# A change to a kernel

A Trainium2 kernel in raw Bass. Each change is traced through the code before it is run; then its result is given, and at the end why.

## The inputs

From the reference program:

~~~python
kernel_name = 'mk_conv_preact_d2_conv_nhwc256_9af07e'
~~~

The reference program's inputs, by name, type and shape:

~~~text
x: float32 [16, 112, 112, 256]
L0_conv_kernel: float32 [3, 3, 256, 1]
L1_conv_ca_w1: float32 [16, 256]
L1_conv_ca_w2: float32 [256, 16]
L1_conv_lsa_w: float32 [7, 7, 2, 1]
L1_conv_A: float32 [1, 16]
L1_conv_d_w: float32 [1, 1]
L1_conv_d_b: float32 [1]
L1_conv_B_w: float32 [16, 1]
L1_conv_B_b: float32 [16]
L1_conv_C_w: float32 [16, 1]
L1_conv_C_b: float32 [16]
L1_conv_bn_gamma: float32 [256]
L1_conv_bn_beta: float32 [256]
~~~

## The kernel

This version passes the check below. Parts that the changes do not touch are left out, as marked.

~~~python
import concourse.bass as bass
from concourse import mybir
from contextlib import ExitStack
def binary_conv_then_gated_ssm_block(
    nc: bass.Bass,
    x_d: bass.AP,
    conv_k_d: bass.AP,
    w1_d: bass.AP,
    w2_d: bass.AP,
    lsa_d: bass.AP,
    A_d: bass.AP,
    d_w_d: bass.AP,
# ... lines 13 to 20 left out
):
# ... lines 22 to 26 left out
    AX = mybir.AxisListType.X
    P = 128
    NB, H, W, C = x_d.shape
    HW = H * W
    NJ = C // P
    GS = C // 32
    RS = 16
    NS = H // RS
    SP = RS * W
    NT = SP // P
    TG = NT // 2
    TP = TG * P
    RT = TP // W
    HB = RT // 2 * W
    NTILE = NS * NJ * 2
    H2 = H // 2
    HP, WP = H2 + 2, W + 2
    PACK = 64.0
    HALF = (PACK + 1) / 2
    ROUND = 1.5 * 2 ** 23 * PACK
# ... lines 47 to 51 left out
    NPQ = HW // P
    TC = 1024
    NQB = -(-NT // 4)
    EPS = 1e-5
    assert HB * 2 == TP and NT % 2 == 0 and NB % GI == 0
    x1_d = nc.dram_tensor("x1_scratch", (NB, NJ, P, HW), fp32, kind="Internal").ap()
    feat_d = nc.dram_tensor("feat_scratch", (2, NB, HW), fp32, kind="Internal").ap()
    ssm_d = nc.dram_tensor("ssm_scratch", (NGRP, 3, GI, HW), fp32, kind="Internal").ap()
    y_d = nc.dram_tensor("y_scratch", (NGRP, 2 * GI, HW), fp32, kind="Internal").ap()
    bands_d = nc.dram_tensor("bands_scratch", (H, KS * 2 * H), fp32, kind="Internal").ap()
    gate_d = nc.dram_tensor("gate_scratch", (3, NB, HW), bf16, kind="Internal").ap()
    ctx = ExitStack()
    with ctx:
        def sb(name, shape, dt=fp32):
            return ctx.enter_context(nc.sbuf_tensor(name, shape, dt))
        def pb(name, shape, dt=fp32):
            return ctx.enter_context(nc.psum_tensor(name, shape, dt))
# ... lines 69 to 74 stand in the diff
        xc = [sb(f"xc{b}", [P, NJ, SP]) for b in range(2)]
        xg = [xc[b // 2][:, :, :].rearrange("p j n -> p (j n)")[:, b % 2 * SP:(b % 2 + 1) * SP].rearrange(
# ... lines 77 to 79 left out
        signs_raw = sb("signs", [P, NJ * HP * WP], bf16)
        signs = signs_raw[:, :].rearrange("p (j h w) -> p j h w", j=NJ, h=HP)
        border = sb("border", [P, NJ])
        hsum = sb("hsum", [P, SP])
        squares = hsum[:, 0:SP // 2].bitcast(bf16)
        SQ = TP // 4
        srow = [hsum[:, SP // 2 + b * 2 * SQ:SP // 2 + (b + 1) * 2 * SQ].rearrange("p (a n) -> p a n", a=2)
                for b in range(2)]
        scratch = sb("scratch", [P, 4 * TP], fp16)
        packed, low_p = ([scratch[:, (2 * k + b) * TP:(2 * k + b + 1) * TP] for b in range(2)] for k in range(2))
# ... lines 90 to 94 left out
        groups = sb("groups", [P, P])
# ... lines 96 to 98 left out
        w1 = sb("w1", [P, NJ, NRED])
        w2 = sb("w2", [NRED, C])
# ... lines 101 to 109 stand in the diff
        hid = sb("hid", [NRED, 1])
        cur = sb("cur", [P, 2, NJ])
# ... lines 112 to 114 left out
        pmax = sb("pmax", [P, 2 * NS * TG])
        pmax_rows = sb("pmax_rows", [2 * NS * TG, P])
# ... lines 117 to 120 left out
        turn = bank[0:2]
        tile_ps = bank[2]
        max_ps = [bank[3][:, 0:512], bank[3][:, 512:1024]]
        grp_ps = tile_ps[:, 1008:1008 + NJ]
        st_ps = tile_ps[:, 1000:1000 + 2 * NJ]
        hid_ps = tile_ps[0:NRED, 960:962]
        gate_ps = tile_ps[:, 980:980 + NJ]
        x_strips = x_d.rearrange("b h w c -> b (h w) c")
# ... lines 129 to 131 left out
        NU = H2 // RT
        assert NU == NS and NTILE == 4 * NU and NU >= 4
# ... lines 134 to 143 stand in the diff
        class Steps:
            def __init__(self, eng, done, base):
# ... lines 146 to 167 left out
        x_in = [sem(f"x_in{b}") for b in range(3)]
        turned = sem("turned")
        evacuated = sem("evacuated")
        xsum_made = sem("xsum_made")
        grp_made = sem("grp_made")
        mean_steps = sem("mean_steps")
        sign_steps = sem("sign_steps")
        signs_made = sem("signs_made")
# ... lines 176 to 179 left out
        squared = sem("squared")
        stored = [[sem(f"stored{u}_{j}") for j in range(NJ)] for u in range(NU)]
# ... lines 182 to 191 left out
        gexp_in = sem("gexp_in")
# ... lines 193 to 205 left out
        SIGN_STEPS = 2 * NJ + NJ * NU
        ST1, ST2, ST3, ST5, ST6 = 7, 6, 8, 1, 6
        ST_STEPS = ST1 + ST2 + ST3 + ST5 + ST6
        NP = 2 * NU
        NRED_STEPS = 2 * NP
# ... lines 211 to 233 stand in the diff
                def load_next_g(i, c):
                    sp.wait_ge(maxed, i * NP + c - 3)
                    sp.wait_ge(summed, i * NP + c - 3)
                    load_g(i, c)
# ... lines 238 to 244 stand in the diff
                                 srow[s % 2][0:P:32, :, :]).then_inc(sum_out[s % 2], 16)
                def max_out(i):
# ... lines 247 to 249 left out
                for dst, src in ((kraw, conv_k_d), (w1, w1_d), (w2, w2_d), (gammas, gamma_d), (betas, beta_d)):
                    sp.dma_start(dst[:], src).then_inc(params_in, 16)
                for p in range(3):
                    load_x(0, p)
                sp.dma_start(lsa[:, :], lsa_d.broadcast_to([H, KS * KS * 2])).then_inc(lsa_in, 16)
                for p in range(3, NP):
                    load_next_x(0, p)
# ... lines 257 to 265 left out
                def image(i):
                    more, channels = i + 1 < NB, i >= 1
                    if more:
                        sp.wait_ge(turned, i * NTILE + NTILE)
                        for p in range(3):
                            load_x(i + 1, p)
# ... lines 272 to 274 left out
                    if channels:
                        for u in range(NU):
                            for j in range(NJ):
                                sp.wait_ge(stored[u][j], i * 16)
                        if i == 1:
                            sp.wait_ge(bands_out, 16)
                        if i >= 2:
                            sp.wait_ge(maxed, (i - 1) * NP)
                            sp.wait_ge(summed, (i - 1) * NP)
                        for c in range(4):
                            load_g(i - 1, c)
# ... lines 286 to 301 stand in the diff
                        sums_out(i - 1, 4)
                for i in range(NB):
# ... lines 304 to 310 left out
                for u in range(NU):
                    for j in range(NJ):
                        sp.wait_ge(stored[u][j], 16 * NB)
                sp.wait_ge(feats_out, 16 * NB + 1)
                for b in range(2):
                    sp.wait_ge(sum_out[b], NB * 16 * turns(b, 2, NS) + 1)
            @block.gpsimd
            def _(pool):
# ... lines 319 to 322 left out
                steps(nc.gpsimd.memset(groups[:, :], 1.0))
                view = groups[:, :].rearrange("p (g c) -> p g c", c=GS)
                steps(nc.gpsimd.affine_select(out=view, in_=view, compare_op=ALU.is_ge, fill=0.0,
                                              base=0, pattern=[[-GS, P // GS], [0, GS]], channel_multiplier=1))
                steps(nc.gpsimd.affine_select(out=view, in_=view, compare_op=ALU.is_ge, fill=0.0,
                                              base=GS - 1, pattern=[[GS, P // GS], [0, GS]], channel_multiplier=-1))
# ... lines 329 to 335 left out
            @block.scalar
            def _(act):
# ... lines 338 to 350 stand in the diff
                def pack(i, k, first):
                    u, j = divmod(k, NJ)
                    act.wait_ge(convolved, i * (NU * NJ) + k + 1)
                    if not (first and k < 2):
                        act.wait_ge(added, i * NTILE + 2 * k - 2)
                    nc.scalar.activation(packed[k % 2].rearrange("p (b n) -> p b n", b=2),
                                         banks(turn[k % 2], HB), ACT.Identity, bias=border[:, j:j + 1],
                                         accum_out=packsum_p[:, j, u:u + 1]).then_inc(unpack_in, 1)
                def square(i, u, j, first):
# ... lines 360 to 367 stand in the diff
                    nc.scalar.activation(st[:, 6, :], st[:, 5, :], ACT.Ln).then_inc(ln_made, 1)
# ... lines 369 to 373 left out
                def gate_exp(i):
                    act.wait_ge(gexp_in, i + 1)
                    nc.scalar.activation(st[:, 12, :], st[:, 11, :], ACT.Exp).then_inc(gexp_made, 1)
                def apply_gate(i, c, resident=False):
# ... lines 378 to 380 left out
                    if resident and c >= 4:
                        act.wait_ge(maxed, i * NP + c - 3)
                        act.wait_ge(summed, i * NP + c - 3)
                    if not resident:
                        act.wait_ge(g_in[b], i * (16 * turns(b, 4, NP)) + 16 * (c // 4 + 1))
                    for j in range(NJ):
                        src = xt[:, j, c * TP:(c + 1) * TP] if resident else xg[b][:, j, :]
                        ins = nc.scalar.activation(xg[b][:, j, :], src, ACT.Identity, bias=gbias[:, j:j + 1],
# ... lines 389 to 394 left out
                def average(i, c):
                    s, b = c // 2, c // 2 % 2
                    act.wait_ge(summed, i * NP + c + 1)
                    if c % 2 == 0:
# ... lines 399 to 416 stand in the diff
                        if h == 1 and i >= 2:
# ... lines 418 to 420 left out
                        if h == 0 and channels:
# ... lines 422 to 424 left out
                        if h == 1 and channels:
                            gate_exp(i - 1)
                        if h >= 3 and channels:
# ... lines 428 to 434 stand in the diff
                        average(i - 1, 9)
                    evacuate_next(2)
                    evacuate_next(3)
# ... lines 438 to 448 stand in the diff
                        apply_gate(i - 1, 13)
# ... lines 450 to 458 left out
                for c in range(NP):
# ... lines 460 to 462 left out
                average(NB - 1, NP - 1)
                max_rows(NB - 1)
            @block.vector
            def _(dve):
# ... lines 467 to 469 left out
                steps(nc.vector.tensor_scalar(kval[:, :, :], kraw[:, :, :], 0.0, 4.0, ALU.is_ge, ALU.mult))
                steps(nc.vector.tensor_scalar(kval[:, :, :], kval[:, :, :], -2.0, None, ALU.add))
                steps(nc.vector.tensor_reduce(border[:, :], kval[:, :, :], AX, ALU.add))
# ... lines 473 to 478 left out
                for dh in range(KS):
                    for m in range(2 * KS):
# ... lines 481 to 485 left out
                        else:
                            dve.wait_ge(band_steps, n - 2 * KS + 1)
                            ins = nc.vector.scalar_tensor_tensor(
                                bands0[:, dw, k, :], shifts[:, dh:dh + H], lsa[:, at:at + 1], bands0[:, dw, k, :],
                                ALU.mult, ALU.add)
# ... lines 491 to 523 stand in the diff
                    base = i * (3 * NU * NJ) + 3 * k
                    dve.wait_ge(unpack_in, i * (NU * NJ) + k + 1)
                    nc.vector.tensor_scalar(low_p[b], packed[b], ROUND, ROUND, ALU.add, ALU.subtract
                                            ).then_inc(unpack_steps, 1)
                    dve.wait_ge(unpack_steps, base + 1)
                    nc.vector.tensor_tensor(packed[b], packed[b], low_p[b], ALU.subtract).then_inc(unpack_steps, 1)
                    nc.vector.tensor_scalar(low_p[b], low_p[b], 1.0 / PACK, 0.0, ALU.mult, ALU.add,
# ... lines 531 to 537 stand in the diff
                m1, e2, d, var, rs, t, xmean = (st[:, k, :] for k in (2, 3, 4, 5, 7, 8, 10))
                def image_sums(i):
                    steps = Steps(dve, st_steps, i * ST_STEPS)
# ... lines 541 to 551 stand in the diff
                    steps(nc.vector.tensor_reduce(st[:, 1, :], x1sq_p[:, :, :], AX, ALU.add))
                    dve.sem_inc(sums_made, 1)
                    assert steps.n == ST1
                def image_variance(i):
                    steps = Steps(dve, st_steps, i * ST_STEPS + ST1)
                    dve.wait_ge(st_made, i + 1)
                    steps(nc.vector.tensor_scalar(m1, st_ps[:, 0:NJ], 1.0 / (GS * HW), None, ALU.mult))
                    steps(nc.vector.tensor_scalar(e2, st_ps[:, NJ:2 * NJ], 1.0 / (GS * HW), None, ALU.mult))
                    steps(nc.vector.tensor_tensor(d, m1, xmean, ALU.subtract))
                    steps(nc.vector.tensor_tensor(d, d, d, ALU.mult))
                    steps(nc.vector.tensor_tensor(var, e2, d, ALU.subtract))
                    steps(nc.vector.tensor_scalar(var, var, 0.0, EPS, ALU.max, ALU.add))
                    dve.sem_inc(var_made, 1)
                    assert steps.n == ST2
                def attention_inputs(i):
# ... lines 567 to 570 left out
                    steps(nc.vector.tensor_scalar(t, t, -0.5, 1.5, ALU.mult, ALU.add))
                    steps(nc.vector.tensor_tensor(rs, rs, t, ALU.mult))
                    steps(nc.vector.scalar_tensor_tensor(t, st[:, 0, :], 1.0 / HW, m1, ALU.mult, ALU.subtract))
# ... lines 574 to 578 left out
                def gate_argument(i):
# ... lines 580 to 582 left out
                    dve.sem_inc(gexp_in, 1)
                    assert steps.n == ST5
                def image_gate(i):
                    steps = Steps(dve, st_steps, i * ST_STEPS + ST1 + ST2 + ST3 + ST5)
                    dve.wait_ge(gexp_made, i + 1)
                    steps(nc.vector.tensor_scalar(st[:, 13, :], st[:, 12, :], 1.0, None, ALU.add))
# ... lines 589 to 596 left out
                def max_halves(i, c):
                    dve.wait_ge(gated, i * NP + c + 1)
# ... lines 599 to 602 left out
                def reduce_blocks(i, c):
# ... lines 604 to 606 left out
                    for q in range(2):
                        t0, t1 = 4 * q, min(4 * q + 4, TG)
                        dve.wait_ge(max_turned, i * NRED_STEPS + 2 * c + q + 1)
                        nc.vector.tensor_reduce(pmax[:, c * TG + t0:c * TG + t1],
                                                max_ps[q][:, 0:(t1 - t0) * P].rearrange("p (t c) -> p t c", c=P),
                                                AX, ALU.max).then_inc(reduced, 1)
                sums_of_x(0)
                mean_of_x(0)
                for h in range(4):
                    make_signs(0, h // 2, h % 2)
                def image(i):
                    more, channels = i + 1 < NB, i >= 1
                    for h in range(NP):
                        u, j = divmod(h, NJ)
                        if u + 2 < NU:
                            make_signs(i, u + 2, j)
                        if h >= 4 and channels:
                            max_halves(i - 1, h - 4)
                        if h >= 5 and channels:
# ... lines 626 to 629 left out
                        if h == 0 and channels:
                            gate_argument(i - 1)
                        if h == 1 and channels:
                            image_gate(i - 1)
# ... lines 634 to 644 stand in the diff
                        max_halves(i - 1, 11)
                        max_halves(i - 1, 12)
                    attention_inputs(i)
                    if channels:
# ... lines 649 to 658 left out
                for c in range(NP):
                    if c + 1 < NP:
                        max_halves(NB - 1, c + 1)
                    reduce_blocks(NB - 1, c)
            @block.tensor
            def _(pe):
# ... lines 665 to 675 stand in the diff
                    for t in range(TG):
                        ins = nc.tensor.transpose(turned_ps(n)[:, t * P:(t + 1) * P],
                                                  xin[b][:, t, j * P:(j + 1) * P], ident[:, :])
# ... lines 679 to 689 stand in the diff
                    pe.wait_ge(fc_in_made, i + 1)
                    for j in range(NJ):
# ... lines 692 to 699 left out
                def channel_sums(i, c):
                    pe.wait_ge(gated, i * NP + c + 1)
# ... lines 702 to 707 left out
                def blocks_back(i, c):
                    pe.wait_ge(maxed, i * NP + c + 1)
                    if c == 0 and i >= 1:
                        pe.wait_ge(rows_made, i)
                    for q in range(2):
                        if c >= 1:
                            pe.wait_ge(reduced, i * NRED_STEPS + 2 * c + q - 1)
                        for t in range(4 * q, min(4 * q + 4, TG)):
# ... lines 716 to 719 left out
                for n in range(NTILE):
                    turn_tile(0, n, n == 0)
# ... lines 722 to 726 left out
                def channels_late(i, c):
                    pe.wait_ge(averaged, i * NP + c)
                    channel_sums(i, c)
                    blocks_back(i, c)
                def image(i):
# ... lines 732 to 749 stand in the diff
                                r = u * RT + b * (RT // 2) + dh
                                moving = signs[:, j, r:r + RT // 2, dw:dw + W]
                                ins = nc.tensor.matmul(turn[h % 2][:, b * 512:b * 512 + HB], taps[:, j, t, :],
                                                       moving, start=t == 0, stop=t == 8)
                        ins.then_inc(convolved, 1)
                        if h == 0:
# ... lines 756 to 758 left out
                            if channels:
                                hidden(i - 1)
                        if h == 1:
                            if channels:
                                gate(i - 1)
                            if i >= 2:
                                channels_late(i - 2, NP - 1)
                        if h == 3 and i >= 2:
                            max_rows(i - 2)
                        if h >= 5 and channels:
# ... lines 769 to 779 stand in the diff
                        turn_next(1)
                    if channels:
                        channels_late(i - 1, 9)
                    turn_next(2)
# ... lines 784 to 794 stand in the diff
                    channels_late(NB - 2, c)
                max_rows(NB - 2)
                hidden(NB - 1)
                gate(NB - 1)
                for c in range(NP):
                    pe.wait_ge(averaged, (NB - 1) * NP + (c if c >= 9 else c - 1))
# ... lines 801 to 804 left out
        NQ = HW // KP
# ... lines 806 to 814 left out
        NROW = 3
        rows = [stage[:, (4 + k) * TC:(5 + k) * TC] for k in range(NROW)]
# ... lines 817 to 819 left out
        WQ = W + KS - 1
        GW = GI * W
        signs32 = signs_raw[0:H, :].bitcast(fp32)
        fpad = [signs32[:, k * NB * WQ:(k + 1) * NB * WQ].rearrange("p (b w) -> p b w", w=WQ) for k in range(2)]
        s_out = signs32[:, 2 * NB * WQ:2 * NB * WQ + NB * W]
# ... lines 825 to 829 left out
        chunks = [(k, g, c0, min(TC, HW - c0)) for k, g in enumerate(order) for c0 in range(0, HW, TC)]
# ... lines 831 to 863 left out
        IB = max(1, 512 // W)
# ... lines 865 to 867 left out
        with nc.Block() as block:
            @block.sync
            def _(sp):
# ... lines 871 to 874 left out
                def load_rows(n):
# ... lines 876 to 879 left out
                    sp.dma_start(rows[b][0:KR, 0:w],
# ... lines 881 to 893 left out
                def load_y(k):
                    done = (k + 1) * NCG
                    for b in range(2):
                        sp.wait_ge(y_out[b], 16 * turns(b, 2, done))
                    if k >= 1:
                        sp.wait_ge(split_made, k)
                    for q in range(2):
                        sp.dma_start(y_in[q].rearrange("h (b w) -> h b w", w=W),
                                     y_d[order[k], q * GI:(q + 1) * GI, :].rearrange("b (h w) -> h b w", w=W)
                                     ).then_inc(y_back, 16)
                def store_gates(k):
                    g = order[k]
                    sp.wait_ge(split_made, k + 1)
                    for q in range(3):
                        sp.dma_start(gate_d[q, g * GI:(g + 1) * GI, :].rearrange("b (h w) -> h b w", w=W),
                                     split[:, q, :].rearrange("h (b w) -> h b w", w=W)).then_inc(gates_out, 16)
# ... lines 910 to 912 left out
                for k in range(2):
                    sp.dma_start(fpad[k][:, :, PAD:PAD + W],
                                 feat_d[k, :, :].rearrange("b (h w) -> h b w", w=W)).then_inc(conv_in, 16)
# ... lines 916 to 940 left out
            def _(act):
# ... lines 942 to 948 left out
                for b in range(NSB):
                    k = min(IB, NB - b * IB)
                    ins = nc.scalar.activation(s_out[:, b * IB * W:(b * IB + k) * W],
                                               s_bank[b // 2][0:H, (b % 2) * 512:(b % 2) * 512 + k * W],
# ... lines 953 to 977 left out
            def _(dve):
# ... lines 979 to 981 left out
                nc.vector.tensor_reduce(states[:, :], ident[:, :].rearrange("p (s i) -> p i s", i=GI), AX, ALU.add
# ... lines 983 to 993 left out
                steps(nc.vector.tensor_scalar(z_px, m_px, dcol[:, 0:1], dcol[:, 1:2], ALU.mult, ALU.add))
                steps(nc.vector.scalar_tensor_tensor(e_px, z_px, -1.0, z_px, ALU.mult, ALU.min))
                dve.wait_ge(delta_act, 1)
                steps(nc.vector.tensor_scalar(u_px, e_px, 1.0, None, ALU.add))
                steps(nc.vector.scalar_tensor_tensor(e_px, u_px, -1.0, e_px, ALU.add, ALU.subtract))
                dve.wait_ge(delta_act, 2)
                steps(nc.vector.tensor_tensor(l_px, l_px, e_px, ALU.subtract))
                steps(nc.vector.scalar_tensor_tensor(l_px, z_px, 0.0, l_px, ALU.max, ALU.add))
                steps(nc.vector.tensor_tensor(u_px, l_px, m_px, ALU.mult))
                steps(nc.vector.tensor_tensor(e_px, u_px, m_px, ALU.mult))
                def scan(n):
# ... lines 1005 to 1011 left out
                    nc.vector.tensor_tensor_scan(hs[n % 2][:, 0:w], decay[n % ND][:, 0:w], dx_ps[n % 2][0:R, 0:w],
                                                 0.0 if c0 == 0 else hs[(n - 1) % 2][:, TC - 1:TC],
                                                 ALU.mult, ALU.add).then_inc(scanned, 1)
                YS = 7
                def join_y(k):
# ... lines 1017 to 1019 left out
                    y0 = y_in[0].rearrange("h (b w) -> h b w", w=W)
# ... lines 1021 to 1125 left out
        with nc.Block() as block:
            @block.sync
            def _(sp):
# ... lines 1129 to 1131 left out
                def step(it, more):
                    for n in range(NN):
                        if n < NS or more:
# ... lines 1135 to 1148 left out
            def _(act):
                act.sem_inc(squared3, Q3)
                with act.Fori(0, NIT) as it:
                    for n in range(NN):
                        for j in range(NJ):
                            act.wait_ge(u_made3, it * (2 * NN) + 2 * n + j + 1 + U3)
                            u = xc[n % 2][:, j, :]
                            nc.scalar.activation(u, u, ACT.Square,
# ... lines 1157 to 1162 left out
            def _(dve):
                dve.sem_inc(u_made3, U3)
                with dve.Fori(0, NIT) as it:
                    for n in range(NN):
# ... lines 1167 to 1172 left out
                        for j in range(NJ):
                            dve.wait_ge(squared3, it * (2 * NN) + 2 * (n - 2) + j + 1 + Q3)
                            nc.vector.scalar_tensor_tensor(
                                fours(xc[n % 2][:, j, :]), fours(slots[s][:, j, :]), curs[:, h, j:j + 1],
                                gate_ps3[n % 2], ALU.add, ALU.mult,
                                accum_out=g1_p[:, j, s:s + 1]).then_inc(u_made3, 1)
                        if s == NS - 1:
                            dve.wait_ge(squared3, it * (2 * NN) + 2 * (n + 1) + Q3)
                            dve.wait_ge(u_made3, it * (2 * NN) + 2 * (n + 1) + U3)
                            for k, t in ((0, g1_p), (1, g2_p)):
                                nc.vector.tensor_reduce(bnsum[:, bass.ds(it * 2 + h, 1), k * NJ:(k + 1) * NJ],
                                                        t[:, :, :].rearrange("p (o j) s -> p o j s", o=1),
                                                        AX, ALU.add).then_inc(reduced3, 1)
                steps = Steps(dve, bn_steps, 0)
                dve.wait_ge(reduced3, 2 * NB)
                count = 1.0 / (NB * HW)
# ... lines 1189 to 1192 left out
                steps(nc.vector.tensor_reduce(bn[:, 0:2, :].rearrange("p a j -> p (a j)"),
                                              wsum[:, :, :].rearrange("p b k -> p k b"), AX, ALU.add))
                mean, e2, t, var, rs = (bn[:, k, :] for k in (0, 1, 2, 3, 5))
                steps(nc.vector.tensor_scalar(bn[:, 0:2, :], bn[:, 0:2, :], count, None, ALU.mult))
                steps(nc.vector.tensor_tensor(t, mean, mean, ALU.mult))
                steps(nc.vector.tensor_tensor(var, e2, t, ALU.subtract))
                steps(nc.vector.tensor_scalar(var, var, 0.0, EPS, ALU.max, ALU.add))
# ... lines 1200 to 1203 left out
                steps(nc.vector.tensor_scalar(t, t, -0.5, 1.5, ALU.mult, ALU.add))
# ... lines 1205 to 1207 left out
                steps(nc.vector.tensor_tensor(t, mean, scale, ALU.mult))
# ... lines 1209 to 1229 left out
        with nc.Block() as block:
            @block.sync
            def _(sp):
                for s in range(NS):
                    sp.sem_inc(arrived4[s], 32)
                def step(it, more):
                    for n in range(NN):
                        h, s = divmod(n, NS)
                        sp.wait_ge(staged, it * (NN * TG) + (n + 1) * TG + E4)
                        sp.dma_start(out_strips[image_at(it, h), s * SP:(s + 1) * SP, :].rearrange("(p t) c -> p t c", t=NT),
                                     outs[n % 2][:, :, :]).then_inc(written[n % 2], 16)
                        if n < NS or more:
# ... lines 1242 to 1250 left out
            def _(pe):
# ... lines 1252 to 1258 left out
                def step(it, more):
                    for n in range(NN):
                        if n + 2 < NN or more:
                            spread(it, n + 2)
                        pe.wait_ge(x2_made, it * (2 * NN) + 2 * (n + 1) + X4)
                        for k in range(TG):
                            if k != 3:
                                pe.wait_ge(staged, it * (NN * TG) + n * TG + (k if k > 3 else k + 1))
# ... lines 1267 to 1278 left out
            def _(act):
# ... lines 1280 to 1282 left out
                def relu(it, n):
                    h = n // NS % 2
                    for j in range(NJ):
                        act.wait_ge(u_made4, it * (2 * NN) + 2 * n + j + 1)
                        u = xc[n % 2][:, j, :]
                        nc.scalar.activation(u, u, ACT.Relu, bias=bn[:, 7, j:j + 1],
                                             scale=curs[:, h, NJ + j:NJ + j + 1]).then_inc(relu_made, 1)
                relu(0, 0)
                def step(it, more):
                    for n in range(NN):
                        if n + 1 < NN or more:
                            relu(it, n + 1)
                        act.wait_ge(written[n % 2], it * (16 * NS) + 16 * (n // 2) + W4)
                        for k in range(TG):
                            act.wait_ge(turned4, it * (NN * TG) + n * TG + k + 1)
# ... lines 1298 to 1305 left out
            def _(dve):
                def make_u(it, n, first=False):
# ... lines 1308 to 1315 left out
                    for j in range(NJ):
                        nc.vector.scalar_tensor_tensor(
                            fours(xc[n % 2][:, j, :]), fours(slots[s][:, j, :]), curs[:, h, j:j + 1],
                            gate_ps4, ALU.add, ALU.mult).then_inc(u_made4, 1)
                dve.sem_inc(x2_made, X4)
                make_u(0, 0, True)
                def step(it, more):
                    for n in range(NN):
                        if n + 1 < NN or more:
                            make_u(it, n + 1)
                        for j in range(NJ):
# ... lines 1327 to 1329 left out
                            nc.vector.tensor_tensor(x1, u, x1, ALU.add).then_inc(x2_made, 1)
# ... lines 1331 to 1335 left out
def kernel(**inputs):
    import numpy as np
    import concourse.bacc as bacc
    from concourse.bass_utils import run_bass_kernel_spmd
    a = {name: np.asarray(value) for name, value in inputs.items()}
    C = a["x"].shape[3]
    halves = lambda v: v.reshape(C // 128, 128, -1).transpose(1, 0, 2)
    arrays = {
# ... lines 1344 to 1353 left out
        "C_w": a["L1_conv_C_w"],
        "C_b": a["L1_conv_C_b"],
# ... lines 1356 to 1362 stand in the diff
        args.append(nc.dram_tensor(name, v.shape, mybir.dt.from_np(v.dtype), kind="ExternalInput").ap())
    out = nc.dram_tensor("out_dram", a["x"].shape, mybir.dt.float32, kind="ExternalOutput").ap()
    binary_conv_then_gated_ssm_block(nc, *args, out)
    return run_bass_kernel_spmd(nc, [arrays], core_ids=[0]).results[0]["out_dram"]
~~~

## The check

Each version is built for the chip and then run in the instruction-level simulator with its race detector on. The run must end, and the outputs must be finite and agree with the reference within bounds. A version can fail by a data race, a semaphore race, a deadlock, NaN or inf, wrong values, a read of memory that it has not written, or a refusal by the build. The simulator fills memory that was never written with NaN and refuses most reads of bytes that still belong to an earlier tile. The race detector takes semaphore waits and drains, with what follows from them, as order. Queue order serves between TensorE's matmuls and transposes, except in the row-tile case below; on another engine it does not order a compute instruction's write after an earlier compute instruction's read, whatever the distance. It also counts as data races, when nothing orders them, two engines on one PSUM bank and 32-partition quadrant, reads included; two matmuls from different row tiles of one tiling mode into one bank and quadrant; and two Pool instructions in which different Q7 cores both read or both write the same 16 partitions, the cores being counted from each operand's start partition. A wait on an engine's compute instruction covers its earlier compute instructions. Most reads of SBUF or PSUM bytes last written under another tensor's name are refused, padding included.

## Change 1, to the kernel above

~~~diff
--- before.py
+++ after.py
@@ -69,6 +69,7 @@
         def sem(name):
             return ctx.enter_context(nc.semaphore(name))
         xt = sb("xt", [P, NJ, HW])
+        last_unit = sb("last_unit", [P, NJ, 2, TP])
         stage = sb("stage", [P, 4 * SP])
         xin = [stage[:, b * SP:(b + 1) * SP].rearrange("p (t c) -> p t c", c=C) for b in range(3)]
         xm = [stage[:, 3 * SP + b * TP:3 * SP + (b + 1) * TP] for b in range(2)]
@@ -101,9 +102,9 @@
         xsum_p = sb("xsum_p", [P, NJ, 2 * NS])
         x1max_p = sb("x1max_p", [P, NJ, 2 * NS])
         x1sq_p = sb("x1sq_p", [P, NJ, NS])
-        xsum = sb("xsum", [P, NJ])
-        mean0 = sb("mean0", [P, NJ])
-        nmean0 = sb("nmean0", [P, NJ])
+        xsum = sb("xsum", [P, 2, NJ])
+        mean0 = sb("mean0", [P, 2, NJ])
+        nmean0 = sb("nmean0", [P, 2, NJ])
         st = sb("st", [P, 16, NJ])
         fc_in = sb("fc_in", [P, NJ, 2])
         hid2 = sb("hid2", [NRED, 2])
@@ -134,10 +135,16 @@
         def unit_px(u, part):
             p0 = part * H2 * W + u * TP
             return p0, p0 + TP
-        def unit_part(j, u, part):
+        def beside(i, u):
+            return u == NU - 1 and (NB - 1 - i) % 2 == 1
+        def unit_part(i, j, u, part):
+            if beside(i, u):
+                return last_unit[:, j, part, :]
             p0, p1 = unit_px(u, part)
             return xt[:, j, p0:p1]
-        def unit(j, u):
+        def unit(i, j, u):
+            if beside(i, u):
+                return last_unit[:, j, :, :]
             return xt[:, j, :].rearrange("p (a n) -> p a n", a=2)[:, :, u * TP:(u + 1) * TP]
         def banks(t, n):
             return t.rearrange("p (b n) -> p b n", n=512)[:, :, 0:n]
@@ -211,23 +218,26 @@
         def sum_ps(c):
             return (tile_ps if c >= 11 else turn[0 if c >= 9 else c % 2])[:, 0:SQ]
         def tile(n):
-            u, part, j = n // 4, n // 2 % 2, n % 2
-            return (u, j, part) if u == NU - 1 else (u, part, j)
+            u, part, j = (n // 4 - 1) % NU, n // 2 % 2, n % 2
+            return (u, j, part) if n >= NTILE - 4 else (u, part, j)
+        def pair(k):
+            return (k - 2) % NP
         rows_ps = max_ps[1][0:2 * NS * TG, 384:384 + P]
         def turned_ps(n):
-            return turn[1] if n >= 4 * (NU - 2) and n % 2 else tile_ps
+            return turn[1] if n >= NTILE - 4 and n % 2 else tile_ps
         def turns(b, ring, n):
             return (n + ring - 1 - b) // ring
         with nc.Block() as block:
             @block.sync
             def _(sp):
-                def load_x(i, p):
+                def load_x(i, k):
+                    p = pair(k)
                     p0, p1 = unit_px(p // 2, p % 2)
-                    sp.dma_start(xin[p % 3], x_strips[i, p0:p1, :].rearrange("(p t) c -> p t c", t=TG)
-                                 ).then_inc(x_in[p % 3], 16)
-                def load_next_x(i, p):
-                    sp.wait_ge(turned, i * NTILE + 2 * (p - 3) + 2)
-                    load_x(i, p)
+                    sp.dma_start(xin[k % 3], x_strips[i, p0:p1, :].rearrange("(p t) c -> p t c", t=TG)
+                                 ).then_inc(x_in[k % 3], 16)
+                def load_next_x(i, k):
+                    sp.wait_ge(turned, i * NTILE + 2 * (k - 3) + 2)
+                    load_x(i, k)
                 def load_g(i, c):
                     sp.dma_start(xg[c % 4], x1_d[i, :, :, c * TP:(c + 1) * TP].rearrange("j c n -> c j n")
                                  ).then_inc(g_in[c % 4], 16)
@@ -238,7 +248,7 @@
                 def store(i, u, j):
                     sp.wait_ge(added, i * NTILE + 4 * u + 2 * j + 2)
                     sp.dma_start(x1_d[i, j, :, :].rearrange("c (a n) -> c a n", a=2)[:, :, u * TP:(u + 1) * TP],
-                                 unit(j, u)).then_inc(stored[u][j], 16)
+                                 unit(i, j, u)).then_inc(stored[u][j], 16)
                 def sums_out(i, s):
                     sp.wait_ge(averaged, i * NP + 2 * s + 2)
                     sp.dma_start(feat_d[0, i, s * SP:(s + 1) * SP].rearrange("(a q n) -> q a n", a=2, q=4),
@@ -286,16 +296,14 @@
                     for h in range(NP):
                         if h >= 1:
                             store(i, (h - 1) // 2, (h - 1) % 2)
-                        if h >= 4 and more:
-                            load_next_x(i + 1, h - 1)
+                        if h >= 3 and more:
+                            load_next_x(i + 1, h)
                         if h >= 5 and channels:
                             load_next_g(i - 1, h - 1)
                         if h == 4 and i >= 2:
                             max_out(i - 2)
                         if h >= 6 and h % 2 == 0 and channels:
                             sums_out(i - 1, (h - 6) // 2)
-                    if more:
-                        load_next_x(i + 1, NP - 1)
                     store(i, NU - 1, NJ - 1)
                     if channels:
                         load_next_g(i - 1, NP - 1)
@@ -338,13 +346,14 @@
                 nc.scalar.preload_act_table_set("natural_log_exp_and_others")
                 for b in range(2):
                     act.sem_inc(sum_out[b], 1)
-                def evacuate(i, n, reuse):
+                def evacuate(i, n):
                     u, part, j = tile(n)
-                    if reuse:
-                        act.wait_ge(stored[u][j], i * 16)
-                        act.wait_ge(squared, (i - 1) * NP + NJ * u + j + 1)
+                    ago = 2 if u == NU - 1 else 1
+                    if i >= ago:
+                        act.wait_ge(stored[u][j], (i - ago + 1) * 16)
+                        act.wait_ge(squared, (i - ago) * NP + NJ * u + j + 1)
                     act.wait_ge(turned, i * NTILE + n + 1)
-                    dst = unit_part(j, u, part).rearrange("c (p t) -> c p t", t=TG)
+                    dst = unit_part(i, j, u, part).rearrange("c (p t) -> c p t", t=TG)
                     src = turned_ps(n)[:, 0:TP].rearrange("c (t p) -> c p t", t=TG)
                     nc.scalar.activation(dst, src, ACT.Identity,
                                          accum_out=xsum_p[:, j, 2 * u + part:2 * u + part + 1]).then_inc(evacuated, 1)
@@ -360,8 +369,8 @@
                     act.wait_ge(added, i * NTILE + 4 * u + 2 * j + 2)
                     if not (first and u == 0 and j == 0):
                         act.wait_ge(squared, i * (NU * NJ) + u * NJ + j)
-                    nc.scalar.activation(squares.rearrange("p (a n) -> p a n", a=2), unit(j, u),
-                                         ACT.Square, bias=nmean0[:, j:j + 1],
+                    nc.scalar.activation(squares.rearrange("p (a n) -> p a n", a=2), unit(i, j, u),
+                                         ACT.Square, bias=nmean0[:, i % 2, j:j + 1],
                                          accum_out=x1sq_p[:, j, u:u + 1]).then_inc(squared, 1)
                 def inverse_deviation(i):
                     act.wait_ge(var_made, i + 1)
@@ -399,18 +408,18 @@
                         act.wait_ge(sum_out[b], i * (16 * turns(b, 2, NS)) + 16 * (s // 2) + 1)
                     nc.scalar.activation(srow[b][:, c % 2, :], sum_ps(c), ACT.Identity).then_inc(averaged, 1)
                 for n in range(NTILE):
-                    evacuate(0, n, False)
+                    evacuate(0, n)
                 def image(i):
                     first, more, channels = i == 0, i + 1 < NB, i >= 1
                     for h in range(NP):
                         u, j = divmod(h, NJ)
-                        if h >= 4 and more:
-                            evacuate(i + 1, 2 * (h - 4), True)
+                        if h >= 2 and more:
+                            evacuate(i + 1, 2 * (h - 2))
                         pack(i, h, first)
                         if h >= 5 and channels:
                             average(i - 1, h - 5)
-                        if h >= 4 and more:
-                            evacuate(i + 1, 2 * (h - 4) + 1, True)
+                        if h >= 2 and more:
+                            evacuate(i + 1, 2 * (h - 2) + 1)
                         if h == 0 and i >= 2:
                             average(i - 2, 11)
                             average(i - 2, 12)
@@ -428,7 +437,7 @@
                             apply_gate(i - 1, h - 3)
                     def evacuate_next(n):
                         if more:
-                            evacuate(i + 1, 4 * (NU - 2) + n, True)
+                            evacuate(i + 1, NTILE - 4 + n)
                     evacuate_next(0)
                     evacuate_next(1)
                     if channels:
@@ -438,11 +447,7 @@
                     if channels:
                         average(i - 1, 10)
                     square(i, NU - 1, 0, first)
-                    evacuate_next(4)
-                    evacuate_next(5)
                     square(i, NU - 1, 1, first)
-                    evacuate_next(6)
-                    evacuate_next(7)
                     if channels:
                         apply_gate(i - 1, 11)
                         apply_gate(i - 1, 12)
@@ -491,33 +496,34 @@
                         ins.then_inc(band_steps, 1)
                 def sums_of_x(i):
                     dve.wait_ge(evacuated, i * NTILE + NTILE)
-                    nc.vector.tensor_reduce(xsum[:, :], xsum_p[:, :, :], AX, ALU.add).then_inc(xsum_made, 1)
+                    nc.vector.tensor_reduce(xsum[:, i % 2, :], xsum_p[:, :, :], AX, ALU.add).then_inc(xsum_made, 1)
                 def mean_of_x(i):
                     steps = Steps(dve, mean_steps, i * 2)
                     dve.wait_ge(grp_made, i + 1)
-                    steps(nc.vector.tensor_scalar(mean0[:, :], grp_ps, 1.0 / (GS * HW), None, ALU.mult))
-                    steps(nc.vector.tensor_scalar(nmean0[:, :], mean0[:, :], -1.0, None, ALU.mult))
-                def compare(dst, rows_of, j, op1, v):
-                    r0, r1 = rows_of
-                    return nc.vector.tensor_scalar(dst, xt[:, j, r0 * W:r1 * W].rearrange("p (h w) -> p h w", w=W),
-                                                   mean0[:, j:j + 1], v, ALU.is_ge, op1)
+                    steps(nc.vector.tensor_scalar(mean0[:, i % 2, :], grp_ps, 1.0 / (GS * HW), None, ALU.mult))
+                    steps(nc.vector.tensor_scalar(nmean0[:, i % 2, :], mean0[:, i % 2, :], -1.0, None, ALU.mult))
+                def x_rows(i, j, u, part, r0, r1):
+                    return unit_part(i, j, u, part).rearrange("p (h w) -> p h w", w=W)[:, r0:r1, :]
+                def compare(dst, x, mean, op1, v):
+                    return nc.vector.tensor_scalar(dst, x, mean, v, ALU.is_ge, op1)
                 def make_signs(i, u, j):
+                    mean = mean0[:, i % 2, j:j + 1]
                     base = i * SIGN_STEPS + (2 * NJ + NJ * u + j if u else 3 * j)
                     if u == 0:
                         row = signs[:, j, 0:1, 1:1 + W]
-                        compare(row, (H2 - 1, H2), j, ALU.mult, PACK).then_inc(sign_steps, 1)
+                        compare(row, x_rows(i, j, NU - 1, 0, RT - 1, RT), mean, ALU.mult, PACK).then_inc(sign_steps, 1)
                         dve.wait_ge(sign_steps, base + 1)
                         nc.vector.tensor_scalar(row, row, 0.5, None, ALU.add)
-                        compare(signs[:, j, HP - 1:HP, 1:1 + W], (H2, H2 + 1), j, ALU.add, PACK / 2
+                        compare(signs[:, j, HP - 1:HP, 1:1 + W], x_rows(i, j, 0, 1, 0, 1), mean, ALU.add, PACK / 2
                                 ).then_inc(sign_steps, 1)
                         base = base + 2
                     r0 = u * RT
                     rows = signs[:, j, 1 + r0:1 + r0 + RT, 1:1 + W]
-                    compare(rows, (H2 + r0, H2 + r0 + RT), j, ALU.mult, PACK).then_inc(sign_steps, 1)
+                    compare(rows, x_rows(i, j, u, 1, 0, RT), mean, ALU.mult, PACK).then_inc(sign_steps, 1)
                     dve.wait_ge(sign_steps, base + 1)
                     nc.vector.scalar_tensor_tensor(
-                        rows, xt[:, j, r0 * W:(r0 + RT) * W].rearrange("p (h w) -> p h w", w=W),
-                        mean0[:, j:j + 1], rows, ALU.is_ge, ALU.add).then_inc(signs_made, 1)
+                        rows, x_rows(i, j, u, 0, 0, RT),
+                        mean, rows, ALU.is_ge, ALU.add).then_inc(signs_made, 1)
                 def add_convolution(i, u, j):
                     k = 2 * u + j
                     b = k % 2
@@ -531,7 +537,7 @@
                                             accum_out=lowsum_p[:, j, u:u + 1]).then_inc(unpack_steps, 1)
                     for part, conv in enumerate((packed[b], low_p[b])):
                         hold(dve, unpack_steps, base + 2 + part)
-                        px = unit_part(j, u, part)
+                        px = unit_part(i, j, u, part)
                         nc.vector.tensor_tensor_reduce(
                             out=px, in0=conv, in1=px, scale=1.0, scalar=-3.0e38, op0=ALU.add, op1=ALU.max,
                             accum_out=x1max_p[:, j, 2 * u + part:2 * u + part + 1]).then_inc(added, 1)
@@ -541,11 +547,11 @@
                     dve.wait_ge(added, i * NTILE + NTILE)
                     steps(nc.vector.tensor_reduce(st[:, 9, :], x1max_p[:, :, :], AX, ALU.max))
                     steps(nc.vector.tensor_reduce(t, packsum_p[:, :, :], AX, ALU.add))
-                    steps(nc.vector.tensor_tensor(t, t, xsum[:, :], ALU.add))
+                    steps(nc.vector.tensor_tensor(t, t, xsum[:, i % 2, :], ALU.add))
                     dve.wait_ge(unpack_steps, i * (3 * NU * NJ) + 3 * NU * NJ)
                     steps(nc.vector.tensor_reduce(st[:, 15, :], lowsum_p[:, :, :], AX, ALU.add))
                     steps(nc.vector.scalar_tensor_tensor(st[:, 0, :], st[:, 15, :], 1.0 - PACK, t, ALU.mult, ALU.add))
-                    steps(nc.vector.tensor_copy(xmean, mean0[:, :]))
+                    steps(nc.vector.tensor_copy(xmean, mean0[:, i % 2, :]))
                     if i >= 1:
                         reduce_blocks(i - 1, 10)
                     dve.wait_ge(squared, i * (NS * NJ) + NS * NJ)
@@ -634,11 +640,14 @@
                     if channels:
                         max_halves(i - 1, 10)
                         reduce_blocks(i - 1, 9)
+                    if more:
+                        sums_of_x(i + 1)
+                    if more:
+                        mean_of_x(i + 1)
+                        make_signs(i + 1, 0, 0)
                     image_sums(i)
                     if more:
-                        sums_of_x(i + 1)
-                        mean_of_x(i + 1)
-                        for h in range(4):
+                        for h in range(1, 4):
                             make_signs(i + 1, h // 2, h % 2)
                     image_variance(i)
                     if channels:
@@ -665,11 +674,11 @@
                 pe.wait_ge(consts_made, 8)
                 def turn_tile(i, n, first=False):
                     u, part, j = tile(n)
-                    p = 2 * u + part
-                    b = p % 3
+                    k = (2 * u + part + 2) % NP
+                    b = k % 3
                     if j == 0:
-                        pe.wait_ge(x_in[b], i * (16 * turns(b, 3, NP)) + 16 * (p // 3 + 1))
-                    if n > 4 * (NU - 2):
+                        pe.wait_ge(x_in[b], i * (16 * turns(b, 3, NP)) + 16 * (k // 3 + 1))
+                    if n > NTILE - 4:
                         pe.wait_ge(evacuated, i * NTILE + n - 1)
                     elif not first:
                         pe.wait_ge(evacuated, i * NTILE + n)
@@ -679,11 +688,9 @@
                     ins.then_inc(turned, 1)
                 def group_sums(i):
                     pe.wait_ge(xsum_made, i + 1)
-                    nc.tensor.matmul(grp_ps, groups[:, :], xsum[:, :], start=True, stop=True).then_inc(grp_made, 1)
-                def stat_sums(i, more):
+                    nc.tensor.matmul(grp_ps, groups[:, :], xsum[:, i % 2, :], start=True, stop=True).then_inc(grp_made, 1)
+                def stat_sums(i):
                     pe.wait_ge(sums_made, i + 1)
-                    if more:
-                        pe.wait_ge(xsum_made, i + 2)
                     nc.tensor.matmul(st_ps, groups[:, :], st[:, 0:2, :].rearrange("p a j -> p (a j)"),
                                      start=True, stop=True).then_inc(st_made, 1)
                 def hidden(i):
@@ -732,18 +739,20 @@
                     first, more, channels = i == 0, i + 1 < NB, i >= 1
                     for h in range(NP):
                         u, j = divmod(h, NJ)
-                        n = 2 * (h - 4)
+                        n = 2 * (h - 2)
                         pe.wait_ge(signs_made, i * NP + 2 * min(u + 1, NU - 1) + j + 1)
                         if not (first and h < 2):
                             pe.wait_ge(unpack_in, i * NP + h - 1)
                         if h == 0 and i >= 2:
                             pe.wait_ge(averaged, (i - 2) * NP + 11)
-                        if h == 4 and i >= 2:
+                        if h == 2 and i >= 2:
                             pe.wait_ge(averaged, (i - 2) * NP + NP)
+                        if h == 2 and channels:
+                            pe.wait_ge(gexp_in, i)
                         if h >= 6 and channels:
                             pe.wait_ge(averaged, (i - 1) * NP + h - 5)
                         for t in range(9):
-                            if t == 5 and h >= 4 and more:
+                            if t == 5 and h >= 2 and more:
                                 turn_tile(i + 1, n)
                             dh, dw = divmod(t, 3)
                             for b in range(2):
@@ -769,11 +778,11 @@
                             pe.wait_ge(unpack_in, i * NP + h)
                             channel_sums(i - 1, h - 5)
                             blocks_back(i - 1, h - 5)
-                        if h >= 4 and more:
+                        if h >= 2 and more:
                             turn_tile(i + 1, n + 1)
                     def turn_next(n):
                         if more:
-                            turn_tile(i + 1, 4 * (NU - 2) + n)
+                            turn_tile(i + 1, NTILE - 4 + n)
                     if channels or more:
                         turn_next(0)
                         pe.wait_ge(unpack_in, i * NP + NP)
@@ -784,11 +793,9 @@
                     turn_next(3)
                     if channels:
                         channels_late(i - 1, 10)
-                    for n in range(4, 8):
-                        turn_next(n)
-                    stat_sums(i, more)
                     if more:
                         group_sums(i + 1)
+                    stat_sums(i)
                 for i in range(NB):
                     image(i)
                 for c in range(11, NP):
@@ -1356,7 +1363,7 @@
         "gamma": halves(a["L1_conv_bn_gamma"])[:, :, 0],
         "beta": halves(a["L1_conv_bn_beta"])[:, :, 0],
     }
-    nc = bacc.Bacc("TRN2", target_bir_lowering=False, num_devices=1)
+    nc = bacc.Bacc("TRN2", target_bir_lowering=False, num_devices=1, dynamic_dma_scratch_size=4096)
     args = []
     arrays = {f"{name}_dram": np.ascontiguousarray(v) for name, v in arrays.items()}
     for name, v in arrays.items():
~~~

### Trace

1. Hunks in order.
   - New SBUF tensor `last_unit`.
   - `xsum`, `mean0` and `nmean0` gain an index `i % 2`.
   - `beside`, `unit_part` and `unit` pick a buffer per image.
   - `tile`, `pair` and `turned_ps` take a new order.
   - `load_x` and `load_next_x` are renumbered, and `store` takes the image.
   - The SP loop loads from h=3.
   - `evacuate` gets `ago`; `square` and the ACT loop change, and four trailing evacuations go.
   - DVE statistics, signs and the order at an image's end change.
   - PE `turn_tile`, `group_sums`, `stat_sums` and the h=2 waits change.
   - The DMA scratch becomes 4096.

2. Sizes. `average(…, NP - 1)` beside calls for 11 and 12, and `apply_gate(i - 1, 13)`, give NP=14 and NU=NS=7, so H=112. Taking W=112: SP=1792, TG=7, TP=896, RT=8, NTILE=28. `last_unit` costs 2·2·896·4 = 14336 bytes and the doubled statistics 24 more. The scratch gives back 12288, so net growth is about 2 KiB. Several allocations are left out, so no total can be formed; the large printed ones (100352 + 28672 + 28672 + 26448 + 7168 + 7168 + 14336) make 212816 of 229376 − 4096 = 225280. Space stays a residual risk.

3. Is every tile turned once? n=0..3 gives u=(0-1)%7=6, n=4..7 gives u=0, and n=24..27 gives u=5 with part and j swapped: (p0,j0), (p1,j0), (p0,j1), (p1,j1). The loop h=2..13 issues 0..23 and `turn_next(0..3)` issues 24..27, 28 in all on both PE and ACT. The counts agree.

4. Input slots. `pair(0)`=12, `pair(1)`=13, `pair(2)`=0. The inverse in `turn_tile`, (2u+part+2)%14, gives u=6 → 0,1; u=0 → 2,3; u=5 → 12,13. Load k waits for turned 2(k-3)+2, which is both tiles of slot k-3. Load 13 waits for 22, covering n=20,21. The next image's first three wait for all 28. The `x_in` totals of 5,5,4 per image fit k//3+1. No slot is overwritten early.

5. Can SP starve PE? PE needs k=h-2 at step h. SP issues k at step k, after stores up to k-1. At k=5 the `max_out` of step 4 stands before it, while PE needs it at h=7. For k=13 SP has passed `sums_out(i-1,3)` at h=12, needing an average from ACT h=12; PE needs k=13 only at `turn_next(1)`. No cycle.

6. Who still reads unit 6's old bytes when image i+1 arrives at h=2? Buffers alternate, so the old owner is image i-1. `ago`=2 gives stored[6][j] ≥ i·16 and squared ≥ (i-1)·14+12+j+1. Example i=2: 32 and 27 or 28, exactly image 1's. The store wait follows `added`, itself behind the signs' reads. Image 1 uses the other buffer unwaited, and nothing read it before. Units 0..5 have `ago`=1 and the former counts. The last image has `beside` false, so resident `xt[:, j, c*TP…]` reads its own data.

7. Shapes and rows. `last_unit[:, j, :, :]` is [P,2,896], as is the xt view. The old row H2-1=55 is unit 6 part 0 row 7, matching `RT - 1, RT`. Row 56 is unit 0 part 1 row 0. Both are evacuated before `make_signs`, since `sums_of_x` waits for all 28.

8. Can the h=2 turning hit `tile_ps` while another engine reads that bank? The Trainium skill's PSUM page makes bank × quadrant the unit. Columns 0..895 span both banks; `gate_ps`, `st_ps`, `grp_ps` and `hid_ps` lie in the second.
   - `gate_ps`, read by `gate_argument(i-1)`, is closed by `pe.wait_ge(gexp_in, i)`.
   - `sum_ps(13)` is closed by averaged ≥ (i-2)·14+14, moved to h==2.
   - `st_ps` is read before `attention_inputs`, ahead of `hidden`'s `fc_in_made`.
   - `grp_ps` is read before the signs that PE waits for.
   - The reader of `hid_ps` is in left-out lines; it feeds `gate` at h=1.

9. Do those waits close a cycle? PE h=1 issues `gate(i-1)` and `channels_late(i-2,13)` before h=2. DVE's `gate_argument` is at its h=0 and needs `gate`. ACT at h=2 evacuates before packing 2, but conv 2 needs only unpack_in i·14+1, from pack 0. ACT's last average of i-2 appears to stand at h=1 in left-out lines. At h=3 PE's `max_rows(i-2)` precedes the second turn; what it awaits was already reached without conv 4, and pack 3 precedes ACT's second evacuation. No cycle appears.

10. Tail tiles. n=25 goes to `turn[1]` after unpack_in i·14+14, so pack 13 has read it. n=26 waits for evacuated 25, freeing `tile_ps` from 24. n=27 waits for 26, freeing `turn[1]` from 25. Conv 1 of the next image is behind signs that wait for 28.

11. Image end. DVE runs `sums_of_x(i+1)`, `mean_of_x`, one sign call, then `image_sums(i)`. PE runs `channels_late(i-1,10)`, `group_sums(i+1)`, `stat_sums(i)`. DVE's `sums_of_x` needs the evacuations, which ACT issues before average 10 and the last squares. `blocks_back(10)` needs `max_halves(10)`, issued before `sums_of_x`. `reduce_blocks(10)` needs that PE work, already ahead of `group_sums`. All four queues advance.

12. Does `stat_sums` lose its guard with the removed `xsum_made` wait? With `more`, `group_sums` carries i+2 earlier on PE; without it no tile is evacuated. Its write beside `grp_ps` is behind `sums_made`, issued after `mean_of_x(i+1)` on DVE. The bank is free.

13. Statistics. `image_sums(i)` reads index i%2 while i+1 writes the other. The earlier readers of that other index are image i-1's: `square` (closed by the squared wait), `group_sums` (by grp_made), the step chain, and `make_signs` (behind convolution and unpack_in). No stale or unordered use is left.

14. Early `make_signs(i+1,0,0)` overwrites rows 0..8 and 57 of j=0. Conv 12 is their last reader; DVE's wait for unpack 12 precedes. `sign_steps` bases keep their sequence, and `range(1, 4)` completes the four calls.

15. Forecast: no fault is found. The riskiest new access is the h=2 transpose into `tile_ps`, closed by `pe.wait_ge(gexp_in, i)` and the moved averaged wait. The SBUF total and left-out users of renamed helpers remain the doubts.

Verdict before the run: it passes the check (chance of passing: 83 in 100).

### Result

The version passed the check. It also gave the right result on a Trainium2 chip.

## Why change 1 passed

A near version failed with a data race:

~~~text
RaceCondition: Single-core race (core 0)
WRITE(nmean0) without proper synchronization with prior op READ(nmean0) which is Activation instruction #83, but this WRITE is only synchronized with Activation instructions through #82.
Prior Instruction I-2255 : ACT Activation wait:S[squared]>=12 out=[dt.bfloat16@hsum_set:[[3584, 128], [1, 1792]], dt.float32@x1sq_p_set+6:[[14, 128], [1, 1]]] in=[dt.float32@last_unit_set:[[3584, 128], [1, 1792]], dt.float32@nmean0_set:[[2, 128], [1, 1]], 1, 0] func=ActivationFunctionType.Square  update:S[squared]++1
[cut]
~~~

From that version to this one (the hunks that bear on the fault; one other is left out):

~~~diff
--- before.py
+++ after.py
@@ -103,7 +103,7 @@
         x1max_p = sb("x1max_p", [P, NJ, 2 * NS])
         x1sq_p = sb("x1sq_p", [P, NJ, NS])
-        xsum = sb("xsum", [P, NJ])
-        mean0 = sb("mean0", [P, NJ])
-        nmean0 = sb("nmean0", [P, NJ])
+        xsum = sb("xsum", [P, 2, NJ])
+        mean0 = sb("mean0", [P, 2, NJ])
+        nmean0 = sb("nmean0", [P, 2, NJ])
         st = sb("st", [P, 16, NJ])
         fc_in = sb("fc_in", [P, NJ, 2])
@@ -371,5 +371,5 @@
                         act.wait_ge(squared, i * (NU * NJ) + u * NJ + j)
                     nc.scalar.activation(squares.rearrange("p (a n) -> p a n", a=2), unit(i, j, u),
-                                         ACT.Square, bias=nmean0[:, j:j + 1],
+                                         ACT.Square, bias=nmean0[:, i % 2, j:j + 1],
                                          accum_out=x1sq_p[:, j, u:u + 1]).then_inc(squared, 1)
                 def inverse_deviation(i):
@@ -497,31 +497,32 @@
                 def sums_of_x(i):
                     dve.wait_ge(evacuated, i * NTILE + NTILE)
-                    nc.vector.tensor_reduce(xsum[:, :], xsum_p[:, :, :], AX, ALU.add).then_inc(xsum_made, 1)
+                    nc.vector.tensor_reduce(xsum[:, i % 2, :], xsum_p[:, :, :], AX, ALU.add).then_inc(xsum_made, 1)
                 def mean_of_x(i):
                     steps = Steps(dve, mean_steps, i * 2)
                     dve.wait_ge(grp_made, i + 1)
-                    steps(nc.vector.tensor_scalar(mean0[:, :], grp_ps, 1.0 / (GS * HW), None, ALU.mult))
-                    steps(nc.vector.tensor_scalar(nmean0[:, :], mean0[:, :], -1.0, None, ALU.mult))
+                    steps(nc.vector.tensor_scalar(mean0[:, i % 2, :], grp_ps, 1.0 / (GS * HW), None, ALU.mult))
+                    steps(nc.vector.tensor_scalar(nmean0[:, i % 2, :], mean0[:, i % 2, :], -1.0, None, ALU.mult))
                 def x_rows(i, j, u, part, r0, r1):
                     return unit_part(i, j, u, part).rearrange("p (h w) -> p h w", w=W)[:, r0:r1, :]
-                def compare(dst, x, j, op1, v):
-                    return nc.vector.tensor_scalar(dst, x, mean0[:, j:j + 1], v, ALU.is_ge, op1)
+                def compare(dst, x, mean, op1, v):
+                    return nc.vector.tensor_scalar(dst, x, mean, v, ALU.is_ge, op1)
                 def make_signs(i, u, j):
+                    mean = mean0[:, i % 2, j:j + 1]
                     base = i * SIGN_STEPS + (2 * NJ + NJ * u + j if u else 3 * j)
                     if u == 0:
                         row = signs[:, j, 0:1, 1:1 + W]
-                        compare(row, x_rows(i, j, NU - 1, 0, RT - 1, RT), j, ALU.mult, PACK).then_inc(sign_steps, 1)
+                        compare(row, x_rows(i, j, NU - 1, 0, RT - 1, RT), mean, ALU.mult, PACK).then_inc(sign_steps, 1)
                         dve.wait_ge(sign_steps, base + 1)
                         nc.vector.tensor_scalar(row, row, 0.5, None, ALU.add)
-                        compare(signs[:, j, HP - 1:HP, 1:1 + W], x_rows(i, j, 0, 1, 0, 1), j, ALU.add, PACK / 2
+                        compare(signs[:, j, HP - 1:HP, 1:1 + W], x_rows(i, j, 0, 1, 0, 1), mean, ALU.add, PACK / 2
                                 ).then_inc(sign_steps, 1)
                         base = base + 2
                     r0 = u * RT
                     rows = signs[:, j, 1 + r0:1 + r0 + RT, 1:1 + W]
-                    compare(rows, x_rows(i, j, u, 1, 0, RT), j, ALU.mult, PACK).then_inc(sign_steps, 1)
+                    compare(rows, x_rows(i, j, u, 1, 0, RT), mean, ALU.mult, PACK).then_inc(sign_steps, 1)
                     dve.wait_ge(sign_steps, base + 1)
                     nc.vector.scalar_tensor_tensor(
                         rows, x_rows(i, j, u, 0, 0, RT),
-                        mean0[:, j:j + 1], rows, ALU.is_ge, ALU.add).then_inc(signs_made, 1)
+                        mean, rows, ALU.is_ge, ALU.add).then_inc(signs_made, 1)
                 def add_convolution(i, u, j):
                     k = 2 * u + j
@@ -547,9 +548,9 @@
                     steps(nc.vector.tensor_reduce(st[:, 9, :], x1max_p[:, :, :], AX, ALU.max))
                     steps(nc.vector.tensor_reduce(t, packsum_p[:, :, :], AX, ALU.add))
-                    steps(nc.vector.tensor_tensor(t, t, xsum[:, :], ALU.add))
+                    steps(nc.vector.tensor_tensor(t, t, xsum[:, i % 2, :], ALU.add))
                     dve.wait_ge(unpack_steps, i * (3 * NU * NJ) + 3 * NU * NJ)
                     steps(nc.vector.tensor_reduce(st[:, 15, :], lowsum_p[:, :, :], AX, ALU.add))
                     steps(nc.vector.scalar_tensor_tensor(st[:, 0, :], st[:, 15, :], 1.0 - PACK, t, ALU.mult, ALU.add))
-                    steps(nc.vector.tensor_copy(xmean, mean0[:, :]))
+                    steps(nc.vector.tensor_copy(xmean, mean0[:, i % 2, :]))
                     if i >= 1:
                         reduce_blocks(i - 1, 10)
~~~

The easiest place to break was the statistics buffer. `mean_of_x(i + 1)` now runs on VectorE before `image_sums(i)`, while ScalarE may still be squaring image i's last unit with `nmean0` as bias. In the earlier passing kernel one copy sufficed, because `image_sums(i)` came first and held `dve.wait_ge(squared, i * (NS * NJ) + NS * NJ)`.

The near version had the single copy. Its message names a Square that waits for `squared>=12`, reads `last_unit` and writes `x1sq_p_set+6`: image 0, u=6, j=0. The unsynchronised write to `nmean0` is likely the one in `mean_of_x(1)`; the part of the message that is printed gives no writer id.

`nmean0[:, i % 2, j:j + 1]` sends the two images to different halves. The same half is rewritten by `mean_of_x(i + 2)`, after VectorE has passed `image_sums(i)` and its wait for all 14 squares.

By the code, the near version had a second fault in program order: `tensor_copy(xmean, mean0[:, :])` and the add of `xsum` in `image_sums(i)` would take image i+1's values. No run shows that one.

The rule comes from the message and the check: a write needs a semaphore order after another engine's read. The Trainium skill likewise says that engines run in parallel and synchronise only through semaphores.

The trace in hindsight. The forecast was right. Step 13 decided it: it gave `image_sums(i)` and image i+1's writes different halves, and for the half being written it listed image i-1's readers, `square` among them, "closed by the squared wait". Steps 11 and 12 supported it by following the new order at an image's end. Step 6's numbers hold for `evacuate(i + 1)`: at loop i=2 they are 32 and 27 or 28. Step 9 rested on left-out lines for the last average of i-2 and for what `max_rows` waits on, and step 8 left the reader of `hid_ps` to such lines. Step 2 could not form the SBUF total; the pass settles that the tensors fit, and that the left-out callers suit the changed helpers.

To carry over. When the next image's statistics are moved ahead of the step that waited for the current image's readers, list every reader of each statistics buffer on every engine, and check that a second copy or another wait covers each one.
